# A change to a kernel

A Trainium2 kernel in Tile. Each change is traced through the code before it is run; then its result is given, and at the end why.

## The reference

~~~python
import numpy as np
import jax
import jax.numpy as jnp
def _softmax(x, axis=-1):
    return jax.nn.softmax(x, axis=axis)
def _gelu(x):
    return jax.nn.gelu(x, approximate=True)
def _silu(x):
    return jax.nn.silu(x)
def _sigmoid(x):
    return jax.nn.sigmoid(x)
def _layernorm(x, axis=-1, eps=1e-05):
    m = jnp.mean(x, axis=axis, keepdims=True)
    v = jnp.var(x, axis=axis, keepdims=True)
    return (x - m) / jnp.sqrt(v + eps)
def _scatter_add(tgt, idx, src, axis=0):
    return tgt.at[idx].add(src)
def _segment_sum(src, seg, n):
    return jax.ops.segment_sum(src, seg, n)
kernel_name = 'mk_gnn_preln_d1_gnn_r8_3d1fe4'
def setup_inputs(seed: int=0):
    np.random.seed(seed)
    _w = jnp.asarray
    def _rec_inputs():
        import jax
        import jax.numpy as jnp
        _gk = jax.random.key(seed)
        x = -0.0002117 + 1 * jax.random.normal(jax.random.fold_in(_gk, 1), (12500, 256), jnp.float32)
        src = jax.random.randint(jax.random.fold_in(_gk, 2), (200000,), 0, 12500, jnp.int32)
        dst = jax.random.randint(jax.random.fold_in(_gk, 3), (200000,), 0, 12500, jnp.int32)
        _o = jnp.argsort(dst, stable=True)
        src = src[_o]
        dst = dst[_o]
        return (x, src, dst)
    x, src, dst = _rec_inputs()
    def _L0_gnn_setup():
        import jax, jax.numpy as jnp
        import numpy as np
        N = 12500
        D = 256
        E = 37500
        BN_EPS = 1e-05
        def _batchnorm(x, gamma, beta):
            mean = jnp.mean(x, axis=0)
            var = jnp.var(x, axis=0)
            return (x - mean) * jax.lax.rsqrt(var + BN_EPS) * gamma + beta
        key = jax.random.key(seed)
        ks = jax.random.split(key, 8)
        h = jax.random.normal(ks[0], (N, D), dtype=jnp.float32)
        edge_index = jax.random.randint(ks[1], (2, E), 0, N, dtype=jnp.int64)
        W1 = jax.random.normal(ks[2], (D, 2 * D), dtype=jnp.float32) / np.sqrt(D)
        b1 = jnp.zeros((2 * D,), dtype=jnp.float32)
        g1 = jnp.ones((2 * D,), dtype=jnp.float32)
        bt1 = jnp.zeros((2 * D,), dtype=jnp.float32)
        W2 = jax.random.normal(ks[3], (2 * D, D), dtype=jnp.float32) / np.sqrt(2 * D)
        b2 = jnp.zeros((D,), dtype=jnp.float32)
        g2 = jnp.ones((D,), dtype=jnp.float32)
        bt2 = jnp.zeros((D,), dtype=jnp.float32)
        eps_gin = jnp.zeros((), dtype=jnp.float32)
        return {'h': h, 'edge_index': edge_index, 'W1': W1, 'b1': b1, 'g1': g1, 'bt1': bt1, 'W2': W2, 'b2': b2, 'g2': g2, 'bt2': bt2, 'eps_gin': eps_gin}
    _L0_gnn_all = _L0_gnn_setup()
    _L0_gnn_in = {k: v for k, v in _L0_gnn_all.items() if k in ('W1', 'b1', 'g1', 'bt1', 'W2', 'b2', 'g2', 'bt2', 'eps_gin')}
    del _L0_gnn_all
    return {'x': x, 'src': src, 'dst': dst, 'L0_gnn_W1': _L0_gnn_in['W1'], 'L0_gnn_b1': _L0_gnn_in['b1'], 'L0_gnn_g1': _L0_gnn_in['g1'], 'L0_gnn_bt1': _L0_gnn_in['bt1'], 'L0_gnn_W2': _L0_gnn_in['W2'], 'L0_gnn_b2': _L0_gnn_in['b2'], 'L0_gnn_g2': _L0_gnn_in['g2'], 'L0_gnn_bt2': _L0_gnn_in['bt2'], 'L0_gnn_eps_gin': _L0_gnn_in['eps_gin']}
def reference(x, src, dst, L0_gnn_W1, L0_gnn_b1, L0_gnn_g1, L0_gnn_bt1, L0_gnn_W2, L0_gnn_b2, L0_gnn_g2, L0_gnn_bt2, L0_gnn_eps_gin):
    import jax
    import jax.numpy as jnp
    def _L0_gnn_ref(h, edge_index, W1, b1, g1, bt1, W2, b2, g2, bt2, eps_gin):
        import jax, jax.numpy as jnp
        import numpy as np
        N = 12500
        D = 256
        E = 37500
        BN_EPS = 1e-05
        def _batchnorm(x, gamma, beta):
            mean = jnp.mean(x, axis=0)
            var = jnp.var(x, axis=0)
            return (x - mean) * jax.lax.rsqrt(var + BN_EPS) * gamma + beta
        src, dst = (edge_index[0], edge_index[1])
        agg = jax.ops.segment_sum(h[src], dst, num_segments=N)
        z = (1.0 + eps_gin) * h + agg
        t = jnp.dot(z, W1) + b1
        t = jax.nn.relu(_batchnorm(t, g1, bt1))
        conv_out = jnp.dot(t, W2) + b2
        out = jax.nn.relu(_batchnorm(conv_out + h, g2, bt2))
        return out
    edge_index = jnp.stack([src, dst])
    h = jnp.maximum(_layernorm(x, axis=-1), 0.0)
    x = x + _L0_gnn_ref(h, edge_index, L0_gnn_W1, L0_gnn_b1, L0_gnn_g1, L0_gnn_bt1, L0_gnn_W2, L0_gnn_b2, L0_gnn_g2, L0_gnn_bt2, L0_gnn_eps_gin)
    return x
_drawn_inputs = setup_inputs
def setup_inputs(seed=0):
    import zlib
    import numpy as np
    out = dict(_drawn_inputs(seed))
    spreads = {'L0_gnn_b1': (0.0, 0.8),
     'L0_gnn_g1': (1.0, 0.2),
     'L0_gnn_bt1': (0.0, 0.302),
     'L0_gnn_b2': (0.0, 0.8),
     'L0_gnn_g2': (1.0, 0.2),
     'L0_gnn_bt2': (0.0, 0.1)}
    factors = {}
    for name, (base, spread) in spreads.items():
        noise = np.random.default_rng([zlib.crc32(name.encode()), seed]).standard_normal(out[name].shape)
        drawn = base * np.exp(spread * noise) if base else spread * noise
        out[name] = jnp.asarray(drawn.astype(out[name].dtype))
    for name, factor in factors.items():
        out[name] = (out[name] * factor).astype(out[name].dtype)
    return out
~~~

## The kernel

This version passes the check below. Parts that the changes do not touch are left out, as marked.

~~~python
import functools
from contextlib import ExitStack
import concourse.bass as bass
import concourse.tile as tile
from concourse import mybir
# ... lines 6 to 11 stand in the diff
PSUM = bass.MemoryType.PSUM
DRAM = bass.MemoryType.DRAM
# ... lines 14 to 28 stand in the diff
CLOSE = 5
@with_exitstack
def kernel_body(
# ... lines 32 to 46 left out
):
    nc = tc.nc
    N, D = x.shape
    E = src.shape[0]
    H = w1.shape[1]
    DC = D // P
    HC = H // P
    CH = P * R
    NCH = -(-N // CH)
    assert N % R == 0 and E // P >= LEAD * GT
    chunks = []
    for g in range(NCH):
        rows = min(CH, N - g * CH)
        chunks.append((g * CH, rows // R))
    NTILE = -(-E // P)
    full_tiles = E // P
    left = E - full_tiles * P
# ... lines 64 to 69 stand in the diff
    consts = ctx.enter_context(tc.tile_pool(name="consts", bufs=1))
    dram = ctx.enter_context(tc.tile_pool(name="dram", bufs=1, space=DRAM))
    h_tab = dram.tile([N, 2 * D], F32, name="h_tab")
    h_one = dram.tile([N, D], F32, name="h_one")
    def move(eng, sb, table, g, store):
        n0, w = chunks[g]
# ... lines 76 to 85 left out
    nc.gpsimd.iota(jp, pattern=[[1, P]], base=0, channel_multiplier=-1)
    ident = consts.tile([P, P], F32, name="ident")
# ... lines 88 to 92 left out
    srcT = consts.tile([P, NBLK * P], I32, name="srcT")
    dstT = consts.tile([P, NBLK * P], F32, name="dstT")
    shift = consts.tile([P, NG], F32, name="shift")
    base = consts.tile([P, NG], F32, name="base")
    flag = consts.tile([1, 1], I32, name="flag")
    col_i = consts.tile([P, WIDE], I32, name="col_i")
    row_i = consts.tile([P, 1], I32, name="row_i")
# ... lines 100 to 106 stand in the diff
    def slots(ga, t, n=1):
        for lo, hi, tile_ in ga:
            if lo <= t < hi:
# ... lines 110 to 129 left out
    at = 0
    for _, n in vec_list:
# ... lines 132 to 134 left out
    with ExitStack() as es:
        raw = es.enter_context(tc.tile_pool(name="raw", bufs=1))
        ps_t = es.enter_context(tc.tile_pool(name="ps_t", bufs=3, space=PSUM))
        ps_v = es.enter_context(tc.tile_pool(name="ps_v", bufs=1, space=PSUM))
        PART = NBLK * P
        whole = E // PART
# ... lines 141 to 154 left out
        at = 0
# ... lines 156 to 193 left out
        first = raw.tile([P, P], F32, name="first")
        nc.gpsimd.memset(first, 0.0)
        nc.gpsimd.memset(first[0:1, :], 1.0)
        pb = ps_v.tile([P, NG], F32, name="pb")
        nc.tensor.matmul(
# ... lines 199 to 204 stand in the diff
        nc.gpsimd.iota(row_i, pattern=[[0, 1]], base=0, channel_multiplier=1)
        for i in range(EARLY):
            for t in reversed(range(GT)):
                k = i * GT + t
                nc.gpsimd.indirect_dma_start(
                    out=slot(early[i], t), out_offset=None, in_=x,
                    in_offset=bass.IndirectOffsetOnAxis(ap=srcF if k == GT - 1 else srcE[:, k : k + 1], axis=0),
                )
        nc.vector.tensor_sub(shift, pb, place)
# ... lines 214 to 229 stand in the diff
            nc.scalar.activation(
                below[:rows, :n], v[:rows, t0 : t0 + n], AF.Relu, bias=zero[:rows], scale=-1.0,
                accum_out=cnt[:rows, 2 * k : 2 * k + 1],
            )
            nc.vector.reduce_max(top[:rows, k : k + 1], v[:rows, t0 : t0 + n], axis=mybir.AxisListType.X)
            nc.vector.tensor_scalar(
# ... lines 236 to 244 stand in the diff
        nc.vector.tensor_scalar(flag, some, 1.0, None, op0=OP.min)
        nc.scalar.copy(vcols, pv)
    st1 = consts.tile([P, HC, NCH, 6], F32, name="st1")
# ... lines 248 to 250 left out
    def merge(st, mv, count, upto):
# ... lines 252 to 254 left out
        both = st[:, :, upto - 1, :].rearrange("p f (k s) -> p f k s", s=3)
# ... lines 256 to 260 left out
    def norm(pool, st, mv, count, gamma, beta, bias, tag, upto=1):
# ... lines 262 to 264 left out
        of = pool.tile([P, count], F32, name="of" + tag)
# ... lines 266 to 276 left out
        sc, of, sd, mean = (t[:, f : f + 1] for t in to)
# ... lines 278 to 294 left out
        nb = ln.tile([P, R], F32, name="nb")
# ... lines 296 to 302 left out
    def fast():
        parts = []
        for n0, w in chunks:
# ... lines 306 to 312 left out
        def carry(eng, sb, table, g, store):
            n0 = chunks[g][0]
# ... lines 315 to 322 left out
        with ExitStack() as fs:
            keep = fs.enter_context(tc.tile_pool(name="keep", bufs=1))
# ... lines 325 to 330 left out
            h_cols = dram.tile([NCH, P, DC, CH], F32, name="h_cols")
            t_tab = dram.tile([NCH, P, HC, CH], F32, name="t_tab")
            with ExitStack() as es:
# ... lines 334 to 354 stand in the diff
                nc.vector.tensor_copy(col, col_i)
                row = keep.tile([P, 1], F32, name="row")
# ... lines 357 to 362 stand in the diff
                    st = sel.tile([P, n, 3], F32, name="st" + tag, bufs=3)
                    waited = tag == "g" and wait_for(k, nc.vector)
# ... lines 365 to 384 left out
                    nb = sel.tile([P, n], F32, name="nb" + tag, bufs=3)
# ... lines 386 to 413 left out
                def h_halves(g):
# ... lines 415 to 419 left out
                    carry(nc.sync, both_place.rearrange("p c k d -> p c (k d)"), h_tab, g, store=True)
                def turn(g):
# ... lines 422 to 428 stand in the diff
                            )
                        pcs[g].append(ph)
# ... lines 431 to 439 left out
                groups = [(t0, min(GT, NTILE - t0)) for t0 in range(0, NTILE, GT)]
                gathered = {i: early[i] for i in range(EARLY)}
                landing = [tc.alloc_semaphore(f"whole{k}") for k in range(AHEAD + 1 + RING)]
# ... lines 443 to 449 stand in the diff
                    if i >= LEAD:
                        pair = rows_pool.tile([P, 2 * GT, D], F32, name="gt")
                        ga = ((0, GT, pair.rearrange("p (t k) d -> p t (k d)", k=2)),)
                    elif k < EARLY:
                        ga = early[k]
                    else:
                        ga = ((0, GT, singles[k - EARLY]),)
                    for t in reversed(range(t0, t0 + n)):
                        rows = left if t == full_tiles else P
                        fetch = nc.gpsimd.indirect_dma_start(
                            out=slot(ga, t - t0)[:rows], out_offset=None, in_=x if i < LEAD else h_tab,
                            in_offset=bass.IndirectOffsetOnAxis(ap=srcT[:rows, t : t + 1], axis=0),
                        )
                        if i < NG - 2:
                            tc.no_tile_sem_insts.add(fetch.ins.name)
                            tc.add_to_no_dep_group(f"rows{i}", fetch.ins)
                            fetch.then_inc(inside if t > t0 else landing[place_of(i)], 16)
                    if i < NG - 2:
                        uses[place_of(i)] += 1
                        arrival[i] = landing[place_of(i)], 16 * uses[place_of(i)]
                    gathered[i] = ga
                def wait_for(i, eng):
                    if i in arrival:
                        eng.wait_ge(*arrival.pop(i))
                        return True
                def behind(i, reader):
                    tc.declare_no_dep(reader.ins, group=f"rows{i}", reason="its engine waits for the group's semaphore")
# ... lines 477 to 481 left out
                def reach(i):
                    lo, hi = span(i)
                    return range(max(lo, 0) // CH, -(-min(hi, N) // CH))
                zc, ohs, summed, zss, ats, placed, slices = {}, {}, {}, {}, {}, {}, {}
                def z_load(c):
                    n = chunks[c][1] * R
                    zc[c] = zcp.tile([P, DC, CH], F32, name="zc")
                    nc.sync.dma_start(zc[c][:, :, :n], h_cols[c, :, :, :n])
                def z_scale(c):
                    n = chunks[c][1] * R
# ... lines 492 to 498 stand in the diff
                        col[:, :P].unsqueeze(1).to_broadcast([P, n, P]),
                        dstT[:, t0 : t0 + n].unsqueeze(2).to_broadcast([P, n, P]),
                        op=OP.is_equal,
                    )
                halves = []
                def sum_place(i):
                    if i >= LEAD:
                        return ps_s.tile([P, 2, D], F32, name="ps")
                    if not halves:
                        pair = ps_s.tile([P, 2, D], F32, name="ps")
                        halves.extend((pair[:, 1, :], pair[:, 0, :]))
                    return halves.pop()
                def sums(i, among=()):
                    t0, n = groups[i]
                    ga, oh = gathered.pop(i), ohs.pop(i)
# ... lines 514 to 516 left out
                    at = {(k + 1) * n // (len(among) + 1): work for k, work in enumerate(among)}
                    for k, j in enumerate(order):
                        if k in at:
                            at[k]()
                        rows = left if t0 + j == full_tiles else P
# ... lines 522 to 529 left out
                def edges_at(i):
                    t0, n = groups[i]
                    w = width(i)
                    off = sel.tile([P, 1], F32, name="off")
                    nc.vector.tensor_sub(off, shift[:, i : i + 1], row)
                    to = sel.tile([P, GT], F32, name="to")
                    nc.vector.tensor_scalar(to[:, :n], dstT[:, t0 : t0 + n], off, None, op0=OP.add)
                    ohs[i] = []
# ... lines 538 to 544 stand in the diff
                            col[:, :w].unsqueeze(1).to_broadcast([P, m, w]),
                            to[:, k : k + m].unsqueeze(2).to_broadcast([P, m, w]),
                            op=OP.is_equal,
                        )
                        ohs[i] += [oh[:, j, :] for j in range(m)]
                def sums_at(i, among=()):
                    t0, n = groups[i]
                    ga, oh, w = gathered.pop(i), ohs.pop(i), width(i)
                    if i < NG - 1:
                        pz = [ps_s.tile([P, 2, D], F32, name="ps")[:, 0, :] for _ in range(DC)]
                    else:
                        pz = [ps_z.tile([P, DC, WIDE], F32, name="pz2")[:, 0, :] for _ in range(DC)]
                    at = {k * n // (len(among) + 1): work for k, work in enumerate(among, 1)}
                    for j in reversed(range(n)):
                        if n - 1 - j in at:
                            at[n - 1 - j]()
                        rows = left if t0 + j == full_tiles else P
# ... lines 562 to 566 left out
                                    rhs=oh[j][:rows].bitcast(F32R),
                                    start=(j == n - 1 and k == 0), stop=(j == 0 and k == 1),
                                )
# ... lines 570 to 575 stand in the diff
                            zss[i], ps.rearrange("p k d -> p d k"), axis=mybir.AxisListType.X, op=OP.add
                        )
                    else:
                        copy(zss[i], ps)
                def spots(i):
                    ats[i] = sel.tile([P, WIDE], F32, name="at", bufs=3)
                    n = width(i)
                    nc.vector.tensor_scalar(ats[i][:, :n], col[:, :n], shift[:, i : i + 1], None, op0=OP.is_equal)
                def put(i):
# ... lines 585 to 599 stand in the diff
                            for d in range(DC):
                                nc.vector.tensor_add(side[:, d, :], pz[d][:, a - lo : b - lo], side[:, d, :])
                            continue
                        nc.vector.tensor_add(side, pz[:, :, a - lo : b - lo], side)
                def slice_of(c, f):
                    n = chunks[c][1] * R
# ... lines 606 to 612 stand in the diff
                            rhs=zc[c][:, d, :n], start=(d == 0), stop=(d == DC - 1),
                        )
                    slices[c, f] = ph
                    if f == HC - 1:
                        del zc[c]
                def take(c, f, copy=nc.scalar.copy):
# ... lines 619 to 625 stand in the diff
                    copy(ts[:, :n], ph[:, :n])
                    eng.dma_start(t_tab[c, :, f, :n], ts[:, :n])
                def finish(c):
# ... lines 629 to 634 left out
                        relu_of(pair0[f // DC], f)
                    for part in (2, 3):
                        for k in range(DC):
# ... lines 638 to 647 stand in the diff
                    gather(i)
                for i in range(FRONT):
                    edges(i)
                for k in range(2):
                    look(gathered[k], GT // 2, "g", k)
                    root("g", k)
                scale("g", 0)
                relus(gathered[0], GT, gathered[0], "g", 0)
# ... lines 656 to 677 stand in the diff
                    if i + 1 < LEAD:
                        relus(gathered[i + 1], GT, gathered[i + 1], "g", i + 1)
# ... lines 680 to 696 left out
                    for c in scales.get(i, ()):
                        z_scale(c)
# ... lines 699 to 705 stand in the diff
                    queue = queue[1:]
                    def slice_ups():
                        for c, f in taken:
                            slice_of(c, f)
# ... lines 710 to 721 stand in the diff
                        gather(i + AHEAD)
                    if i == DIRECT - 1:
                        for part, place in enumerate(pair0):
                            nc.sync.dma_start(place, t_tab[part // 2, :, part % 2 * DC : part % 2 * DC + DC, :])
                    if i < DIRECT:
                        spots(i)
                    if i + FRONT < DIRECT:
# ... lines 729 to 736 stand in the diff
                        merge(st1, mv1, HC, NCH - 1)
                    while near < i:
# ... lines 739 to 743 left out
                        if near < DIRECT:
                            put(near)
                        near += 1
# ... lines 747 to 753 stand in the diff
                        slice_of(c, f)
                        take(c, f)
# ... lines 756 to 765 left out
                    queue = []
                assert added == near == NG and whole == NCH and not zc, list(zc)
            tin = fs.enter_context(tc.tile_pool(name="tin", bufs=1, reuse_waits="tile"))
            ax, az, by, bv = ([], [], [], [])
            for k in range(2):
                for side, name in ((ax, "ax"), (az, "az"), (by, "by"), (bv, "bv")):
                    side.append(tin.tile([P, DC, CH], F32, name=f"{name}{k}"))
            ax.append(tin.tile([P, DC, CH], F32, name="ax2"))
# ... lines 774 to 779 left out
            late = fs.enter_context(tc.tile_pool(name="late", bufs=1, reuse_waits="tile"))
# ... lines 781 to 784 left out
            xin = fs.enter_context(tc.tile_pool(name="xin", bufs=XIN, reuse_waits="tile"))
# ... lines 786 to 798 left out
            with tc.tile_pool(name="ps_y", bufs=2, space=PSUM, reuse_waits="tile") as ps_y:
# ... lines 800 to 987 left out
            with tc.tile_pool(name="ps_o", bufs=4, space=PSUM, reuse_waits="tile") as ps_o:
# ... lines 989 to 1031 left out
    def general():
        NT = -(-(N + P + 1) // P) * P
        agg = [dram.tile([NT, D], F32, name=f"agg{k}") for k in range(COPIES)]
        with ExitStack() as gs_:
            keep = gs_.enter_context(tc.tile_pool(name="gkeep", bufs=1))
# ... lines 1037 to 1040 left out
            spare = keep.tile([P, 1], F32, name="spare")
# ... lines 1042 to 1049 left out
            with tc.tile_pool(name="gln", bufs=3) as ln, tc.tile_pool(name="zer", bufs=1) as zp:
# ... lines 1051 to 1074 left out
            with ExitStack() as es:
                ps_row = es.enter_context(tc.tile_pool(name="ps_row", bufs=2, space=PSUM))
# ... lines 1077 to 1079 left out
                acc = es.enter_context(tc.tile_pool(name="acc", bufs=4))
# ... lines 1081 to 1083 left out
                def gather(i):
                    t0, n = groups[i]
                    gs = []
                    for t in range(t0, t0 + n):
                        gt = gat.tile([P, D], F32, name="ggt")
                        nc.gpsimd.indirect_dma_start(
                            out=gt, out_offset=None, in_=h_one,
                            in_offset=bass.IndirectOffsetOnAxis(ap=srcT[:, t : t + 1], axis=0),
                        )
                        gs.append(gt)
                    gathered[i] = gs
                def add_up(i):
                    q, n = groups[i]
                    row = ps_row.tile([P, GROUP, P], F32, name="row")
# ... lines 1098 to 1108 left out
                    shift = sel.tile([P, GROUP], F32, name="shift")
# ... lines 1110 to 1222 left out
                    ot = ysb.tile([P, R, D], F32, name="got")
                    nc.vector.tensor_add(ot[:w], po[:w], xt[:w])
                    move(nc.scalar, ot, out, g, store=True)
    off = nc.values_load(flag, min_val=0, max_val=1, skip_runtime_bounds_check_because="it is 0 or 1")
# ... lines 1227 to 1248 left out
    shape = tuple(inputs["x"].shape)
# ... lines 1250 to 1254 left out
~~~

## The check

Each version is built for the chip and then run in the instruction-level simulator with its race detector on. The run must end, and the outputs must be finite and agree with the reference within bounds. A version can fail by a data race, a semaphore race, a deadlock, NaN or inf, wrong values, a read of memory that it has not written, or a refusal by the build. The simulator fills memory that was never written with NaN and refuses most reads of bytes that still belong to an earlier tile. Tile gives a tile its slot at its first write; tiles of one tag take their slots in the order in which the code first writes them, while other ready work may be reordered; a deadlock over slots is found when the kernel is built.

## Change 1, to the kernel above

~~~diff
--- before.py
+++ after.py
@@ -6,6 +6,7 @@
 from concourse._compat import with_exitstack
 F32 = mybir.dt.float32
 F32R = mybir.dt.float32r
+F8 = mybir.dt.float8e4
 I32 = mybir.dt.int32
 AF = mybir.ActivationFunctionType
 OP = mybir.AluOpType
@@ -14,15 +15,22 @@
 P = 128
 R = 4
 EPS = 1e-5
-GT = 12
+GT = 10
 MARGIN = 64
 AHEAD = 4
 LEAD = 30
 EARLY = 2
 FRONT = 2
-RING = 4
+RING = 3
 LOW = 8
+HIGH = 4
 XIN = 1
+SETS = 2
+JOINT = 12
+WIN = 12
+BLK = 10
+PACE = 2
+RINGS = 12
 COPIES = 2
 GROUP = 4
 GAHEAD = 3
@@ -64,6 +72,17 @@
     NG = -(-NTILE // GT)
     assert max(LEAD, NCH) < NG - CLOSE
     STEP = -(-N * P * GT // E)
+    LINE = NG - SETS * JOINT
+    LAST = LINE - CLOSE
+    ENTER = [LAST - 1 - -(-JOINT // PACE)]
+    ENTER = [(LEAD + ENTER[0]) // 2, ENTER[0]]
+    zones = [range(ENTER[z] + z * JOINT, ENTER[z] + (z + 1) * JOINT) for z in range(SETS)]
+    counted = [i for zone in zones for i in zone]
+    line = [i for i in range(NG) if i not in counted]
+    pos = {i: k for k, i in enumerate(line)}
+    NT = len(counted) * GT
+    ROWS = GT * WIN
+    assert ENTER[0] > LEAD + 4 and GT * WIN <= P and zones[-1][-1] < NG - CLOSE - 2
     WIDE = P + 2 * MARGIN
     NBLK = -(-max(NTILE, NG * GT) // P)
     PU = -(-max(NTILE, NG * GT) // NBLK)
@@ -100,7 +119,7 @@
     srcE = consts.tile([P, EARLY * GT], I32, name="srcE")
     srcF = consts.tile([P, 1], I32, name="srcF")
     lands = [
-        (consts.tile([P, LOW, D], F32, name=f"gta{k}"), consts.tile([P, GT - LOW, D], F32, name=f"gtb{k}"))
+        (consts.tile([P, LOW, D], F32, name=f"gta{k}"), consts.tile([P, HIGH, D], F32, name=f"gtb{k}"))
         for k in range(EARLY)
     ]
     early = [((0, LOW, a), (LOW, GT, b)) for a, b in lands]
@@ -199,6 +218,12 @@
             pb, lhsT=first, rhs=dstT[:, : NG * GT].rearrange("p (g t) -> p g t", t=GT)[:, :, 0],
             start=True, stop=True,
         )
+        pf = ps_v.tile([P, NT], F32, name="pf")
+        for z, zone in enumerate(zones):
+            nc.tensor.matmul(
+                pf[:, z * JOINT * GT : (z + 1) * JOINT * GT], lhsT=first,
+                rhs=dstT[:, zone[0] * GT : (zone[-1] + 1) * GT], start=True, stop=True,
+            )
         place = raw.tile([P, NG], I32, name="place")
         nc.gpsimd.iota(place, pattern=[[STEP, NG]], base=-MARGIN, channel_multiplier=0)
         nc.gpsimd.iota(col_i, pattern=[[1, WIDE]], base=0, channel_multiplier=0)
@@ -214,16 +239,20 @@
         nc.vector.tensor_copy(base, pb)
         rel = raw.tile([P, NG * GT], F32, name="rel")
         relative(rel, pb)
+        within = raw.tile([P, NT], F32, name="within")
+        for z, zone in enumerate(zones):
+            at = slice(z * JOINT * GT, (z + 1) * JOINT * GT)
+            nc.vector.tensor_sub(within[:, at], dstT[:, zone[0] * GT : (zone[-1] + 1) * GT], pf[:, at])
         below = raw.tile([P, NG * GT], F32, name="below")
-        top = raw.tile([P, 3], F32, name="top")
-        cnt = raw.tile([P, 6], F32, name="cnt")
+        top = raw.tile([P, 4], F32, name="top")
+        cnt = raw.tile([P, 8], F32, name="cnt")
         nc.vector.memset(cnt, 0.0)
-        ends = raw.tile([P, 2], F32, name="ends")
-        for k, end in enumerate((P, 2 * MARGIN + 1)):
+        ends = raw.tile([P, 3], F32, name="ends")
+        for k, end in enumerate((P, 2 * MARGIN + 1, WIN)):
             nc.vector.memset(ends[:, k : k + 1], float(1 - end))
         zero = raw.tile([P, 1], F32, name="zero")
         nc.vector.memset(zero, 0.0)
-        checks = [(rel, 0, P, full_tiles, 0), (shift, 0, P, NG, 1)]
+        checks = [(rel, 0, P, full_tiles, 0), (shift, 0, P, NG, 1), (within, 0, P, NT, 2)]
         if left:
             checks.append((rel, full_tiles, left, 1, 0))
         for k, (v, t0, rows, n, e) in enumerate(checks):
@@ -236,9 +265,9 @@
                 cnt[:rows, 2 * k + 1 : 2 * k + 2], top[:rows, k : k + 1], ends[:rows, e : e + 1], 0.0,
                 op0=OP.add, op1=OP.max,
             )
-        pc = ps_v.tile([P, 6], F32, name="pc")
+        pc = ps_v.tile([P, 8], F32, name="pc")
         nc.tensor.matmul(pc[:1, :], lhsT=ones, rhs=cnt, start=True, stop=True)
-        both = raw.tile([1, 6], F32, name="both")
+        both = raw.tile([1, 8], F32, name="both")
         nc.vector.tensor_copy(both, pc[:1, :])
         some = raw.tile([1, 1], F32, name="some")
         nc.vector.reduce_sum(some, both, axis=mybir.AxisListType.X)
@@ -334,21 +363,94 @@
                 rows_pool = es.enter_context(tc.tile_pool(name="rows", bufs=RING))
                 sel = es.enter_context(tc.tile_pool(name="sel", bufs=2))
                 zcp = es.enter_context(tc.tile_pool(name="zc", bufs=4))
-                tsp = es.enter_context(tc.tile_pool(name="ts", bufs=4))
+                tsp = es.enter_context(tc.tile_pool(name="ts", bufs=2))
                 ps_i = es.enter_context(tc.tile_pool(name="ps_i", bufs=1, space=PSUM))
                 ps_s = es.enter_context(tc.tile_pool(name="ps_s", bufs=2, space=PSUM))
                 ps_z = es.enter_context(tc.tile_pool(name="ps_z", bufs=2, space=PSUM))
-                ps_t = es.enter_context(tc.tile_pool(name="ps_t2", bufs=3, space=PSUM))
+                wide = es.enter_context(tc.tile_pool(name="wide", bufs=1))
+                unit = es.enter_context(tc.tile_pool(name="unit", bufs=2))
+                banks = {}
+                bank_stack = ExitStack()
+                def open_banks(**sizes):
+                    bank_stack.close()
+                    for name, bufs in sizes.items():
+                        banks[name] = bank_stack.enter_context(
+                            tc.tile_pool(name="ps_" + name, bufs=bufs, space=PSUM, reuse_waits="tile")
+                        )
+                es.push(bank_stack)
+                open_banks(t=3)
                 es.enter_context(tc.manual_schedule())
                 lead = [rows_pool.tile([P, 2 * GT, D], F32, name="gt") for _ in range(RING)]
-                singles = [lead[2][:, :GT, :], lead[2][:, GT:, :], lead[3][:, :GT, :]]
-                x_places = [lead[0][:, R * k : R * (k + 1), :] for k in range(4)]
-                h_places = [lead[0][:, R * k : R * (k + 1), :] for k in (4, 5)] + [lead[1][:, :R, :]]
+                acc = [
+                    tile_[:, 2 * k : 2 * k + 2, :].rearrange("p k d -> p (k d)")
+                    for pair in lands for tile_ in pair for k in range(tile_.shape[1] // 2)
+                ]
+                lead_rows = wide.tile([P, RINGS, 2 * D], F32, name="stream").rearrange("p j (k d) -> p (j k) d", d=D)
+                spread = wide.tile([P, JOINT * GT * P // 4], F32, name="spread")
+                singles = [
+                    spread[:, : GT * D].rearrange("p (t d) -> p t d", d=D),
+                    lead_rows[:, :GT, :], lead_rows[:, GT : 2 * GT, :],
+                ]
+                x_places = [lead[1][:, R * k : R * (k + 1), :] for k in range(4)]
+                h_places = [lead[0][:, R * k : R * (k + 1), :] for k in range(3)]
                 col_places = [
-                    lead[1][:, R * k : R * (k + 1), :].rearrange("p c d -> p (c d)").rearrange("p (d n) -> p d n", d=DC)
-                    for k in (1, 2)
+                    lead[2][:, R * k : R * (k + 1), :].rearrange("p c d -> p (c d)").rearrange("p (d n) -> p d n", d=DC)
+                    for k in range(2)
                 ]
-                both_place = lead[3][:, GT : GT + 2 * R, :].rearrange("p (c k) d -> p c k d", k=2)
+                both_place = lead[0][:, 3 * R : 5 * R, :].rearrange("p (c k) d -> p c k d", k=2)
+                digits = spread.bitcast(F8).rearrange("p (j t b) -> p j t b", t=GT, b=P)
+                places_of = [slice(zone[0] * GT, (zone[-1] + 1) * GT) for zone in zones]
+                lowT = srcT.bitcast(F32)
+                spare = lead_rows[:, 2 * GT :, :].rearrange("p k d -> p (k d)")
+                def prepare():
+                    at = 0
+                    def scratch(rows, cols, kind=F32):
+                        nonlocal at
+                        at += cols
+                        return spare[:rows, at - cols : at].bitcast(kind)
+                    small = ps_z.tile([P, 2, D], F32, name="pz2")
+                    tops, spot = small[:, 0, : JOINT * GT], small[:ROWS, 1, : len(counted)]
+                    where = scratch(GT, ROWS, I32)
+                    nc.gpsimd.iota(where, pattern=[[1, ROWS]], base=0, channel_multiplier=-WIN)
+                    wheref, beyond, pick = (scratch(GT, ROWS) for _ in range(3))
+                    nc.vector.tensor_copy(wheref, where)
+                    nc.vector.tensor_scalar(beyond, wheref, 0.0, None, op0=OP.is_ge)
+                    nc.vector.scalar_tensor_tensor(pick, wheref, float(WIN), beyond, op0=OP.is_lt, op1=OP.mult)
+                    heads, begin = (scratch(GT, len(counted), I32) for _ in range(2))
+                    headf, off = (scratch(GT, len(counted)) for _ in range(2))
+                    part, partf = scratch(P, JOINT * GT, I32), scratch(P, JOINT * GT)
+                    for z, zone in enumerate(zones):
+                        of = slice(z * JOINT, (z + 1) * JOINT)
+                        nc.scalar.dma_start(
+                            heads[:, of],
+                            bass.AP(
+                                tensor=dst.tensor, offset=dst.offset + zone[0] * GT * P,
+                                ap=[[P, GT], [GT * P, JOINT], [1, 1]],
+                            ),
+                        )
+                        nc.gpsimd.iota(
+                            begin[:, of], pattern=[[STEP, JOINT]], base=STEP * zone[0] - MARGIN, channel_multiplier=WIN
+                        )
+                        here = places_of[z]
+                        nc.tensor.matmul(
+                            tops, lhsT=ident[:, 0:1].to_broadcast([P, P]), rhs=dstT[:, here], start=True, stop=True
+                        )
+                        nc.vector.tensor_sub(dstT[:, here], dstT[:, here], tops)
+                        nc.vector.tensor_scalar(part, srcT[:, here], 7, None, op0=OP.arith_shift_right)
+                        nc.vector.tensor_copy(partf, part)
+                        nc.vector.scalar_tensor_tensor(
+                            dstT[:, here], partf, float(WIN), dstT[:, here], op0=OP.mult, op1=OP.add
+                        )
+                        nc.vector.tensor_scalar(part, srcT[:, here], P - 1, None, op0=OP.bitwise_and)
+                        nc.vector.tensor_copy(lowT[:, here], part)
+                    nc.vector.tensor_copy(headf, heads)
+                    nc.vector.tensor_sub(off, headf, begin)
+                    nc.tensor.matmul(spot, lhsT=pick, rhs=off, start=True, stop=True)
+                    for z, zone in enumerate(zones):
+                        nc.vector.tensor_scalar(
+                            shift[:ROWS, zone[0] : zone[-1] + 1], spot[:, z * JOINT : (z + 1) * JOINT],
+                            row[:ROWS], None, op0=OP.add,
+                        )
                 near_pe = ps_i.tile([P, WIDE + NG], F32, name="col")
                 col, start = near_pe[:, :WIDE], near_pe[:, WIDE:]
                 nc.vector.tensor_copy(start, base)
@@ -357,6 +459,7 @@
                 nc.vector.tensor_copy(row, row_i)
                 relative(dstT, start)
                 nc.vector.tensor_scalar(shift, shift, row, None, op0=OP.add)
+                prepare()
                 moments, scaled = {}, {}
                 def look(v, pairs, tag, k):
                     n = 2 * pairs
@@ -422,7 +525,7 @@
                     ht = hts.pop(g)
                     pcs[g] = []
                     for d in range(DC):
-                        ph = ps_t.tile([P, CH], F32, name="ph")
+                        ph = banks["t"].tile([P, CH], F32, name="ph")
                         for c in range(len(parts[g])):
                             nc.tensor.transpose(
                                 ph[:, c * P : (c + 1) * P], ht[:, c, d * P : (d + 1) * P], ident
@@ -443,7 +546,7 @@
                 inside = tc.alloc_semaphore("inside")
                 uses, arrival = [0] * len(landing), {}
                 def place_of(i):
-                    return i % (AHEAD + 1) if i < LEAD else AHEAD + 1 + i % RING
+                    return i % (AHEAD + 1) if i < LEAD else AHEAD + 1 + pos[i] % RING
                 def gather(i):
                     t0, n = groups[i]
                     k = i % (AHEAD + 1)
@@ -492,7 +595,7 @@
                     nc.scalar.activation(zc[c][:, :, :n], zc[c][:, :, :n], AF.Copy, scale=gin1)
                 def edges(i):
                     t0, n = groups[i]
-                    ohs[i] = sel.tile([P, GT, P], F32, name="oh", bufs=FRONT + 2)
+                    ohs[i] = sel.tile([P, GT, P], F32, name="oh", bufs=FRONT + 1)
                     oh = ohs[i][:, :n, :]
                     nc.vector.tensor_tensor(
                         oh.bitcast(F32R) if i >= LEAD else oh,
@@ -538,7 +641,7 @@
                     per = GT * P // w
                     for k in range(0, n, per):
                         m = min(per, n - k)
-                        oh = sel.tile([P, GT, P], F32, name="oh", bufs=FRONT + 2)
+                        oh = sel.tile([P, GT, P], F32, name="oh", bufs=FRONT + 1)
                         oh = oh.rearrange("p t c -> p (t c)")[:, : m * w].rearrange("p (t c) -> p t c", c=w)
                         nc.vector.tensor_tensor(
                             oh.bitcast(F32R),
@@ -570,6 +673,12 @@
                     placed[i] = pz
                 def hold(i, copy=nc.scalar.copy):
                     zss[i] = sel.tile([P, D], F32, name="zs", bufs=3)
+                    if i in counted:
+                        nc.vector.tensor_reduce(
+                            zss[i][:ROWS], acc[counted.index(i) % JOINT][:ROWS].rearrange("p (k d) -> p d k", k=2),
+                            axis=mybir.AxisListType.X, op=OP.add,
+                        )
+                        return
                     ps = summed.pop(i)
                     if i >= LEAD:
                         nc.vector.tensor_reduce(
@@ -585,15 +694,17 @@
                     zs, at = zss.pop(i), ats.pop(i)
                     pz = ps_z.tile([P, DC, WIDE], F32, name="pz2")
                     n = width(i)
+                    rows = ROWS if i in counted else P
                     for d in range(DC):
                         nc.tensor.matmul(
-                            pz[:, d, :n], lhsT=zs[:, d * P : (d + 1) * P], rhs=at[:, :n], start=True, stop=True
+                            pz[:, d, :n], lhsT=zs[:rows, d * P : (d + 1) * P], rhs=at[:rows, :n], start=True, stop=True
                         )
                     placed[i] = pz
                 def add(i):
                     lo, hi = span(i)
                     pz = placed.pop(i)
                     for c in reach(i):
+                        assert all(c != waiting for _, waiting in to_scale), (i, c)
                         a, b = max(lo, c * CH, 0), min(hi, (c + 1) * CH, N)
                         side = zc[c][:, :, a - c * CH : b - c * CH]
                         if isinstance(pz, list):
@@ -606,7 +717,7 @@
                     if c == NCH - 1 and f >= 2:
                         ph = ps_z.tile([P, DC, WIDE], F32, name="pz2").rearrange("p d w -> p (d w)")
                     else:
-                        ph = ps_t.tile([P, CH], F32, name="ph")
+                        ph = banks["t"].tile([P, CH], F32, name="ph")
                     for d in range(DC):
                         nc.tensor.matmul(
                             ph[:, :n], lhsT=w1s[:, d, f * P : (f + 1) * P],
@@ -619,7 +730,7 @@
                     n = chunks[c][1] * R
                     ph = slices.pop((c, f))
                     nc.vector.bn_stats(st1[:, f, c, :], ph[:, :n])
-                    keep_t(c, f, ph, copy, nc.scalar)
+                    keep_t(c, f, ph, copy, nc.sync)
                 def keep_t(c, f, ph, copy, eng):
                     n = chunks[c][1] * R
                     ts = tsp.tile([P, CH], F32, name="ts")
@@ -638,10 +749,113 @@
                             relu_of(pair0[part], part % 2 * DC + k)
                     for f in range(HC):
                         keep_t(c, f, slices.pop((c, f)), nc.vector.tensor_copy, nc.sync)
-                def first(c):
-                    return min(i for i in range(NG) if c in reach(i))
-                def last(c):
-                    return max(i for i in range(NG) if c in reach(i))
+                touching = {c: [i for i in range(NG) if c in reach(i)] for c in range(NCH)}
+                def added_at(i):
+                    if i in counted:
+                        k = counted.index(i)
+                        return ENTER[k // JOINT] + k % JOINT // PACE
+                    return min(i + 4, LEAD) if pos[i] < LEAD else pos[i] + 1
+                blocks = [(a * P, min(P, N - a * P)) for a in range(-(-N // P))]
+                NB = len(blocks)
+                units = []
+                for z in range(SETS):
+                    for r in range(-(-NB // BLK)):
+                        for j in range(JOINT):
+                            units.append((z, r, j, z * NB + r * BLK + BLK * j // JOINT, min(BLK, NB - r * BLK)))
+                least = [min(u[3] for u in units[k:]) for k in range(len(units))]
+                marked, fill_of, counts, products = {}, {}, {}, {}
+                loaded = 0
+                def h_loads(n):
+                    nonlocal loaded
+                    upto = least[n] + len(ring) if n < len(units) else 0
+                    upto = min(upto, max(u[3] + u[4] for u in units))
+                    while loaded < upto:
+                        n0, rows = blocks[loaded % NB]
+                        nc.sync.dma_start(ring[loaded % len(ring)][:rows], h_tab[n0 : n0 + rows, :])
+                        loaded += 1
+                def tiles_of(n):
+                    z, _, j, _, _ = units[n]
+                    at = zones[z][j] * GT
+                    return slice(at, at + GT)
+                def marks(n):
+                    if n >= len(units):
+                        return
+                    z, r, j, b0, nb = units[n]
+                    if r == 0:
+                        nc.vector.tensor_tensor(
+                            digits[:, j], col[:, :P].unsqueeze(1).to_broadcast([P, GT, P]),
+                            lowT[:, tiles_of(n)].unsqueeze(2).to_broadcast([P, GT, P]), op=OP.is_equal, saturate=False,
+                        )
+                    mk = unit.tile([P, GT, BLK * WIN], F8, name="mk")
+                    done = 0
+                    while done < nb:
+                        a0 = (b0 + done) % NB
+                        m = min(nb - done, NB - a0)
+                        w = m * WIN
+                        nc.vector.scalar_tensor_tensor(
+                            mk[:, :, done * WIN : done * WIN + w],
+                            col[:, :w].unsqueeze(1).to_broadcast([P, GT, w]), float(a0 * WIN),
+                            dstT[:, tiles_of(n)].unsqueeze(2).to_broadcast([P, GT, w]),
+                            op0=OP.add, op1=OP.is_equal, saturate=False,
+                        )
+                        done += m
+                    marked[n] = mk
+                def fill(n, t0, m):
+                    _, _, j, _, nb = units[n]
+                    w = nb * WIN
+                    if n not in counts:
+                        counts[n] = unit.tile([P, BLK, ROWS], F32, name="counts")
+                    pm = banks["c"].tile([P, CH], F32, name="pm")[:, : m * w].rearrange("p (t w) -> p t w", w=w)
+                    for k in range(m):
+                        nc.tensor.matmul(
+                            pm[:, k, :], lhsT=digits[:, j, t0 + k, :], rhs=marked[n][:, t0 + k, :w],
+                            start=True, stop=True,
+                        )
+                    nc.scalar.copy(
+                        counts[n][:, :nb, :].bitcast(F32R).rearrange("p a (t d) -> p t a d", d=WIN)[:, t0 : t0 + m],
+                        pm.rearrange("p t (a d) -> p t a d", d=WIN),
+                    )
+                def weigh(n, k0, k1):
+                    _, _, _, b0, nb = units[n]
+                    if k0 == 0:
+                        products[n] = ps_z.tile([P, DC, WIDE], F32, name="pz2").rearrange("p d w -> p (d w)")
+                    for k in range(k0, min(k1, nb)):
+                        rows = blocks[(b0 + k) % NB][1]
+                        nc.tensor.matmul(
+                            products[n][:ROWS], lhsT=counts[n][:rows, k, :].bitcast(F32R),
+                            rhs=ring[(b0 + k) % len(ring)][:rows].bitcast(F32R),
+                            start=(k == 0), stop=(k == nb - 1),
+                        )
+                def collect(n):
+                    _, r, j, _, _ = units[n]
+                    got = products.pop(n)[:ROWS]
+                    del counts[n]
+                    if r == 0:
+                        nc.scalar.copy(acc[j][:ROWS], got)
+                    else:
+                        nc.vector.tensor_add(acc[j][:ROWS], got, acc[j][:ROWS])
+                def fills_of(n):
+                    nb = units[n][4]
+                    per = CH // (nb * WIN)
+                    return [(t, min(per, GT - t)) for t in range(0, GT, per)]
+                def close_unit(n):
+                    weigh(n, 0, BLK)
+                    collect(n)
+                def unit_step(n):
+                    z = units[n][0]
+                    open_ = n - 1 if n and units[n - 1][0] == z and n - 1 in counts else None
+                    if n == 0:
+                        marks(0)
+                    h_loads(n)
+                    marks(n + 1)
+                    todo = fills_of(n)
+                    for k, (t0, m) in enumerate(todo):
+                        if open_ is not None and k == 2:
+                            weigh(open_, 0, BLK // 2)
+                        fill(n, t0, m)
+                    if open_ is not None:
+                        weigh(open_, 0 if len(todo) < 3 else BLK // 2, BLK)
+                        collect(open_)
                 for g in range(3):
                     x_chunk(g)
                 for i in range(EARLY, min(AHEAD, NG)):
@@ -656,22 +870,24 @@
                 look_chunk(0)
                 root("c", 0)
                 queue, loads, scales, taken = [], {}, {}, []
+                to_scale = []
                 for c in range(NCH):
-                    k = min(max(first(c) - 2, c + 2), NG - CLOSE - 1)
+                    begins = min(added_at(i) for i in touching[c])
+                    k = min(max(begins - 5, c + 2), LAST - 1)
                     loads.setdefault(k, []).append(c)
-                    scales.setdefault(min(max(first(c) + 1, c + 3), NG - CLOSE), []).append(c)
-                    assert c + 1 < k <= first(c) + 4 and c < LEAD - AHEAD
+                    scales.setdefault(min(max(begins - 2, c + 3), LAST), []).append(c)
+                    assert c + 1 < k < begins and c < LEAD - AHEAD
                 added = whole = 0
-                for i in range(NG - CLOSE):
+                for i in range(LEAD):
                     before = added
-                    gather(i + AHEAD)
+                    gather(line[i + AHEAD])
                     if 0 < i <= NCH:
                         turn(i - 1)
                     if i + 1 < LEAD:
                         scale("g", i + 1)
                     if i < NCH:
                         scale("c", i)
-                    edges(i + FRONT)
+                    edges(line[i + FRONT])
                     if i >= 2:
                         spots(i - 2)
                         hold(i - 2)
@@ -699,7 +915,7 @@
                     def puts():
                         if i >= 3:
                             put(i - 3)
-                    while last(whole) < before:
+                    while touching[whole][-1] < before:
                         queue += [(whole, f) for f in range(HC)]
                         whole += 1
                     taken = queue[:1]
@@ -710,12 +926,82 @@
                     sums(i, (puts, slice_ups))
                     for c in loads.get(i, ()):
                         z_load(c)
-                near = NG - CLOSE - 2
                 for c, f in taken:
                     take(c, f)
-                put(near - 1)
-                for i in range(near, NG - CLOSE):
-                    spots(i)
+                while added <= LEAD - 4:
+                    add(added)
+                    added += 1
+                assert added == LEAD - 3 and LEAD > NCH
+                done = set(range(added))
+                open_banks(c=2, t=1)
+                stream = wide.tile([P, RINGS, 2 * D], F32, name="stream")
+                ring = [stream[:, k, :] for k in range(RINGS)]
+                marks_from = 0
+                times = []
+                for z in range(SETS):
+                    lo, hi = (LEAD, ENTER[0] - 1) if z == 0 else (ENTER[z - 1] + 1, ENTER[z] - 1)
+                    each = len(units) // SETS
+                    times += [lo + k * (hi - lo) / each for k in range(each)]
+                assert each % JOINT == 0
+                ran = 0
+                to_load = sorted((k, c) for k, cs in loads.items() for c in cs if k >= LEAD)
+                to_scale += sorted((k, c) for k, cs in scales.items() for c in cs if k >= LEAD)
+                def open_chunks(s):
+                    while to_load and to_load[0][0] <= s and len(zc) < 4:
+                        z_load(to_load.pop(0)[1])
+                def scale_chunks(s):
+                    while to_scale and to_scale[0][0] <= s and to_scale[0][1] in zc:
+                        z_scale(to_scale.pop(0)[1])
+                for s in range(LEAD, LAST):
+                    i = line[s]
+                    gather(line[s + AHEAD])
+                    open_chunks(s)
+                    fresh = [line[s - 1]]
+                    if s == LEAD:
+                        spots(LEAD - 2)
+                        hold(LEAD - 2)
+                        fresh = [LEAD - 3, LEAD - 2, LEAD - 1]
+                    for z in range(SETS):
+                        if s == ENTER[z]:
+                            close_unit(ran - 1)
+                        if s >= ENTER[z]:
+                            fresh += zones[z][PACE * (s - ENTER[z]) : PACE * (s - ENTER[z] + 1)]
+                    for k in fresh:
+                        if k not in zss:
+                            spots(k)
+                            hold(k)
+                    scale_chunks(s)
+                    edges(line[s + FRONT])
+                    def place_all():
+                        for k in fresh:
+                            put(k)
+                            add(k)
+                            done.add(k)
+                    def slice_now():
+                        if queue:
+                            c, f = queue.pop(0)
+                            slice_of(c, f)
+                            take(c, f)
+                    now = []
+                    while ran + len(now) < len(units) and times[ran + len(now)] < s + 1:
+                        now.append(ran + len(now))
+                    ran += len(now)
+                    works = [functools.partial(unit_step, n) for n in now]
+                    works.insert(min(1, len(works)), functools.partial(sums, i))
+                    works.insert(min(2, len(works)), place_all)
+                    works.insert(min(4, len(works)), slice_now)
+                    if len(queue) > 3:
+                        works.insert(1, slice_now)
+                    for work in works:
+                        work()
+                    while whole < NCH and all(k in done for k in touching[whole]):
+                        queue += [(whole, f) for f in range(HC)]
+                        whole += 1
+                assert ran == len(units) and not counts
+                open_banks(t=3)
+                added = near = NG - CLOSE - 1
+                assert done == set(range(added)), sorted(set(range(added)) - done)
+                spots(near)
                 DIRECT = NG - 2
                 for i in range(NG - CLOSE, NG + 1):
                     if i + AHEAD < NG:
@@ -729,8 +1015,8 @@
                         edges(i + FRONT)
                     if DIRECT <= i + 1 < NG:
                         edges_at(i + 1)
-                    for c in scales.get(i, ()):
-                        z_scale(c)
+                    open_chunks(i - NG + LINE)
+                    scale_chunks(i - NG + LINE)
                     if i == NG - 1:
                         assert whole == NCH - 1
                         sums_at(i)
@@ -747,7 +1033,7 @@
                     while added < near:
                         add(added)
                         added += 1
-                    while whole < NCH and last(whole) < added:
+                    while whole < NCH and touching[whole][-1] < added:
                         queue += [(whole, f) for f in range(HC)]
                         whole += 1
                     def slice_and_take(c, f):
~~~

### Trace

1. Hunks in order.
- `F8` is added. `GT` goes 12→10 and `RING` 4→3; new constants `HIGH=4, SETS=2, JOINT=12, WIN=12, BLK=10, PACE=2, RINGS=12`.
- `LINE, LAST, ENTER, zones, counted, line, pos, NT, ROWS` and an assert.
- `gtb` is `[P, HIGH, D]`.
- New PSUM tile `pf` in `ps_v`; `within`; `top, cnt, ends, pc, both` widened; a fourth check.
- `ts` bufs 4→2; `ps_t2` replaced by `banks`; pools `wide`, `unit`; `acc` aliases `lands`; `lead_rows` (tag `stream`), `spread`; places moved; `prepare()` rewrites `dstT`, `srcT`, `shift`.
- `turn` and `slice_of` use `banks["t"]`; `place_of` uses `pos`; `oh` bufs 4→3.
- `hold` and `put` gain a counted path; `take` stores on `nc.sync`.
- Unit machinery: `h_loads, marks, fill, weigh, collect`.
- Main loop split at `LEAD`; second `stream` tile; `open_banks(c=2, t=1)`, then `t=3`.

2. Constants. NTILE = 1563, full_tiles = 1562, left = 64, NG = 157, STEP = 80, NCH = 25, LINE = 133, LAST = 128. ENTER[0] is first 128−1−6 = 121, so ENTER = [75, 121]. Zones are 75..86 and 133..144. NT = 240, ROWS = 120. The assert: 75 > 34, 120 ≤ 128, 144 < 150. NB = 98, 240 units, `each` = 120, a multiple of 12.

3. First phase PSUM. `ps_t` takes 3 banks; `ps_v` holds `pb, pf, pc, pv`, 4 banks, total 7 by the printed names. `pf` is 960 B. Its two `start=True` matmuls use columns 0..119 and 120..239 and neither accumulates, so clearing bits costs nothing. `checks` has 4 entries; k = 3 writes `cnt[:, 6:8]` and `top[:, 3]`, inside 8 and 4. Does `within` fit `WIN`? With 16 edges per node, 128 sorted edges span about 8 nodes; an excess raises `flag` and selects `general()`, so values stay guarded.

4. Second phase PSUM. `ps_i` `[P, 256+157]` = 1652 B, 1 bank; `ps_s` 2; `ps_z` 2; `t` 3, or `c` 2 + `t` 1: 8 in each phase. `small` is 2 KiB under tag `pz2`. Its `tops` and `spot` share a bank, each written only by start/stop matmuls into one tracked tile. `fill`: w = 120, per = 4, fills (0,4),(4,4),(8,2), 480 columns; for nb = 8, w = 96, per = 5, 480 columns. Both are ≤ 512.

5. SBUF. Printed growth per partition: `rows` 98304→61440 B, `wide` 24576 + 15360, `unit` 2×1200 (padding aside) + 2×4800, `ts` −4096, `oh` 24576→15360, `to` −16. Net: −36864 + 39936 + 12000 − 4096 − 9216 − 16 ≈ +1750 B. The total cannot be formed, since lines 88–92 and 325–330 are left out. This stays an unquantified risk.

6. Aliases. `lead` rows are 0..19: `x_places` take `lead[1]` 0..15, `h_places` `lead[0]` 0..11, `both_place` `lead[0]` 12..19, `col_places` `lead[2]` 0..7. `singles` take `spread[:2560]` of 3840 and `lead_rows` 0..19; `spare` is rows 20..23, 1024 floats. Scratch use: 4×120 + 4×24 + 2×120 = 816 ≤ 1024. `acc` has (4+2)×2 = 12 entries, equal to JOINT, which is why `HIGH` is 4.

7. `prepare` arithmetic. `dstT` is already relative to the group; subtracting `tops` (row 0) leaves dst minus the tile's first dst. Adding 12×(src>>7) gives the key that `marks` compares with `col + a0*WIN`. For p = 12t+d, `shift = head[t] − begin + p = head[t] − place + d`, the node's column in the span. Is that column below WIDE = 256? The shift check bounds the group start at 128, a group spans about 80 and rel ≤ 127, so real nodes land at ≤ 255. `off` subtracts int32 `begin` from fp32 `headf` on VectorE, which converts integers below 2^24. `lowT` overwrites `srcT` only at counted tiles; `gather` receives `line[...]`, and `general()` is the other branch.

8. The ring of h blocks. For round r, b0 = 10r + 10j//12 runs 10r..10r+9, with indices taken mod NB, so each unit j sees 98 consecutive blocks with wrap. In round 9, nb = 8. For j = 11: 9..18, …, 89..98, 99..106, which is 98 blocks. `h_loads(n)` loads up to `least[n] + 12` before `weigh(open_)` of unit n−1 in the same `unit_step`. Does it overwrite a block that n−1 still needs? Take n = 2: b0 = 1, upto = 13, block 12 goes into slot 0. Unit 1 has b0 = 10//12 = 0 and needs blocks 0..9, block 0 in slot 0.

9. Trace step 8 in program order. `unit_step(0)`: `h_loads(0)` loads blocks 0..11, fills 0. `unit_step(1)`: least = 0, no load; `weigh(0)`. `unit_step(2)`: `h_loads(2)` has least[2] = 20//12 = 1, upto = 13, so `ring[12 % 12]` receives block 12. Then `weigh(1, 0, 5)` at k = 0 reads `ring[(0+0) % 12]`, written just before in the code. Tile orders the read after that load, so there is no race, but the matmul multiplies the counts for block 0 by rows 1536..1663 of `h_tab`. No printed line delays `h_loads(n)` or uses `least[n-1]`. The same holds whenever b0 advances: n = 3 (b0 2) replaces block 1, which unit 2 needs. b0 for j = 0..11 is 0,0,1,2,3,4,5,5,6,7,8,9, then 10, so 10 of each 12 units weigh their first block against the wrong rows. About a tenth of the messages in most counted groups are wrong, finite values. Across the zone change, unit 119 (b0 99) is closed at s = 75, and times[120] = 76, so that unit is weighed before further loads.

10. Short block. Block 97 has 84 rows; load and `weigh` both use `[:rows]`. In the misplaced reads every slot was already fully written by blocks 0..11, so no unwritten bytes are read.

11. Untracked gathers. Lead gathers write `spread`, `lead_rows` and `lands` without tile semaphores; their readers wait on `landing`, and `digits`, `acc` and the new `stream` write after tracked readers. Pair gathers begin at i = 26 with `line[30]`; `pos[i] % 3` follows the 3 `gt` slots. With AHEAD = 4 and 3 slots, `gather(line[29])` is still lead; groups 30..33 are issued at i = 26..29. The fourth, 33, needs the slot of 30, released by `sums(30)` at s = 30, which waits on group 30's fetch, earlier in the GpSimd queue. Does `sums(30)` need GpSimd work behind gather 33? None is printed. The loop asserts of `add`, and `c + 1 < k < begins`, depend on `span`, which is left out.

12. Slots. `oh` with 3: `edges(i+2)` reuses the slot of i−1, whose `sums` is earlier. At s = 75 `fresh` has 3 groups for `zs`/`at` with bufs 3. At s = 30, `spots(28)`, `hold(28)`, then 29, with 27 held: 3 live. `counts` and `mk` have 2 live each. FP8 operands hold 0/1, and counts accumulate in fp32 PSUM.

13. Weighing. Step 9 is certain on every schedule provided the fast path runs, which needs all 240 tiles to span ≤ 12 nodes; the mean span is 8 with a spread near 0.7, so that is likely. Earlier possible faults, space (step 5) and slot cycles (step 11), are not shown by printed lines. The forecast is finite but wrong values in the nodes of the counted groups.

Verdict before the run: it gives wrong values (chance of passing: 10 in 100).

### Result

The version gave wrong values.

~~~text
output 0 (12500, 256): relative error 4.793e-02 (under 2e-2 is asked for); farthest at (11211, 41): 2.9990527629852295 for 0.1638040542602539
~~~

## Trying a fix

Step 9 found it. Node 11211 lies likely near group 140 (`STEP` 80 times 140 is 11200), inside zone 133..144. Unit n-1's first block, replaced in `ring` before `weigh`, explains 4.793e-02. `least[n - 1]` must bound the loads made in step n.

~~~diff
--- before.py
+++ after.py
@@ -768,5 +768,5 @@
                 def h_loads(n):
                     nonlocal loaded
-                    upto = least[n] + len(ring) if n < len(units) else 0
+                    upto = least[max(n - 1, 0)] + len(ring) if n < len(units) else 0
                     upto = min(upto, max(u[3] + u[4] for u in units))
                     while loaded < upto:
~~~

Step n now keeps 12 blocks from `least[n - 1]`; unit n-1 needs at most 10 from its start. At the turn `least[119]` is 98, so 98..109 cover unit 119's 99..106; unit 239's last block, 204, is loaded under the cap of 205. A replaced block's last reader is an earlier unit, so no new wait cycle or space arises. A second value fault remains possible but none is seen. Chance of passing: 90 in 100.

The patched version passed the check.

The run confirms that loads bounded by the older unit bring the values within bounds; the patched version was not run on a chip. The patch cures the fault and keeps the ring, giving up one block of prefetch wherever `least` advances, except at the last four advances, where the cap of 205 cuts both bounds. The cause says "must bound", but placing the later calls of `h_loads(n)` behind `collect(open_)` would serve as well, with an early first load kept.

## Why change 1 failed

The deciding rule comes from the code: a ring slot must not be reloaded before the last `weigh` that needs its block. Tile keeps a load and a later read in the order in which the code writes them, so no race is reported and a chip would give the same wrong sums (not run).

Nothing protected these lines before the change: the kernel above has neither the ring nor the deferred `weigh`.

The trace in hindsight. Step 9 decided it, tracing `h_loads(2)` into `ring[12 % 12]` before `weigh(1, 0, 5)`. It overstates in "The same holds whenever b0 advances". In the first zone b0 advances 99 times and 98 units lose their first block: unit 118 is spared because `least[119]` is 98. In the second zone 95 units lose theirs, and the last four advances are spared by the cap of `upto` at 205. The terms that step 5 lists come to 1744 B, but its list is not complete: `shift` and `base` grow with `NG` from 131 to 157 columns, which adds 208 B. The runs settle the doubts of steps 5 and 11: the build found space and no slot cycle. The wrong values show that the fast path ran, and the patched version's pass shows no second fault that the check can see. Step 3's bank total, step 5's space sum and step 11's remarks on `span` and the waits on `landing` rested on left-out lines.

To carry over. When a software pipeline defers the consumer of step n−1 into step n, check that the prefetch into a shared ring is bounded by the oldest block still to be read, or is placed after that read. Tile orders the accesses as written, so the error shows only as wrong values.
